# A change to a kernel

A Trainium2 kernel in raw Bass for eight cores. Each change is traced through the code before it is run; then its result is given, and at the end why.

## The inputs

From the reference program:

~~~python
kernel_name = 'mk_decoder_postln_d2_seqx_r4_b2f7f0'
~~~

The reference program's inputs, by name, type and shape, before any split over the cores:

~~~text
x: float32 [2, 1024, 256]
ctx_1024: float32 [2, 77, 256]
fside_1x16xSxS2_0: float32 [1, 16, 1024, 77]
mask_Bx1xSxS2_ik1: int32 [2, 1, 1024, 77]
L0_attn_gamma_h: float32 [256]
L0_attn_wq_h: float32 [256, 512]
L0_attn_wkv_h: float32 [256, 1024]
L0_attn_wo_h: float32 [512, 256]
L0_attn_ln_g: float32 [256]
L0_attn_ln_b: float32 [256]
L0_attn_wqkv_l: float32 [256, 1536]
L0_attn_wo_l: float32 [512, 256]
L0_attn_rt_q: float32 [256]
L0_attn_rt_kv: float32 [256]
L0_xattn_Wq: float32 [256, 256]
L0_xattn_bq: float32 [256]
L0_xattn_Wk: float32 [256, 256]
L0_xattn_bk: float32 [256]
L0_xattn_Wv: float32 [256, 256]
L0_xattn_bv: float32 [256]
L0_xattn_Wo: float32 [256, 256]
L0_ffn_fast_b: float32 [16, 16]
L0_ffn_w_fc: float32 [1024, 256]
L0_ffn_w_proj: float32 [256, 1024]
L0_ffn_u: float32 [1024, 16]
L0_ffn_v: float32 [16, 256]
L0_ffn_gate: float32 []
L1_attn_qkv_w: float32 [768, 256]
L1_attn_temperature: float32 [16, 1, 1]
L1_attn_proj_w: float32 [256, 256]
L1_attn_proj_b: float32 [256]
L1_xattn_w_out: float32 [256, 256]
L1_ffn_v_first: float32 [4, 512, 256]
L1_ffn_capital_shares: float32 [3]
L1_ffn_ln1_w: float32 [256]
L1_ffn_ln1_b: float32 [256]
L1_ffn_ln2_w: float32 [256]
L1_ffn_ln2_b: float32 [256]
L1_ffn_Wr: float32 [256, 256]
L1_ffn_Wv: float32 [256, 256]
L1_ffn_Wo: float32 [256, 256]
L1_ffn_Ws: float32 [256, 256]
L1_ffn_K_rwkv: float32 [2, 256, 1024]
L1_ffn_V_rwkv: float32 [2, 1024, 256]
L1_ffn_conf_rwkv: float32 [2, 256]
L1_ffn_W1: float32 [256, 256]
L1_ffn_W2: float32 [256, 256]
L1_ffn_W3: float32 [256, 256]
L1_ffn_conf_trans: float32 [256]
L1_ffn_w_diff: float32 [256]
L1_ffn_W_aff: float32 [256, 3]
L1_ffn_W_bridge: float32 [256, 256]
~~~

## The kernel

This version passes the check below. Parts that the changes do not touch are left out, as marked.

~~~python
from contextlib import ExitStack
import concourse.bass as bass
from concourse import mybir
F32 = mybir.dt.float32
FR = mybir.dt.float32r
BF16 = mybir.dt.bfloat16
I32 = mybir.dt.int32
ALU = mybir.AluOpType
ACT = mybir.ActivationFunctionType
AXX = mybir.AxisListType.X
P = 128
B, N, D = 2, 1024, 256
T = N // P
U = T // 2
DC = D // P
NC = 512
NH = N // NC
CORES = 8
CPB = CORES // B
NO = N // CPB
TO = NO // P
# ... lines 22 to 24 left out
PAIRS = H0 * DH // P
# ... lines 26 to 28 left out
WIN = 64
S2 = 77
HG = 4
HID = 1024
HT = HID // P
RANK = 16
LRK = 96
COMB = 6
ROWS = COMB * DK + 1
WP = PAIRS * (T + 2)
WD = WP // 2
LEAD = 3
# ... lines 41 to 46 stand in the diff
FIRST_CONSTS = 4
MASK_CONSTS = 6
CONSTS = 18
ONCE = 10
class Ring:
    def __init__(self, name, banks, full, free):
        self.name, self.banks, self.full, self.free = name, banks, full, free
    def bank(self, k):
        return self.banks[k % len(self.banks)]
def decoder(nc, a, out):
    ctx = ExitStack()
    with ctx:
# ... lines 59 to 62 left out
        X = sb("X", [T, D])
        with ExitStack() as space:
            OHT = space.enter_context(nc.sbuf_tensor("OHT", [P, NSEL // P, N], FR))
        XN = sb("XN", [T, D])
        XT = sb("XT", [2, DC, NP], FR)
        XO = sb("XO", [TO, D])
        XOT = sb("XOT", [DC, NO])
        quarter = sb("quarter", [U])
# ... lines 71 to 77 left out
        ident = sb("ident", [P])
        identb = sb("identb", [P], BF16)
        ones = sb("ones", [P])
# ... lines 81 to 128 left out
        W2P = overlay("W2P", 22016, [HT, D])
        W1P = overlay("W1P", 24064, [DC, HID])
        uW = overlay("uW", 18944, [HT, LRK])
# ... lines 132 to 134 left out
        SQ = overlay("SQ", 0, [NH, 2, HT, NC])
# ... lines 136 to 174 left out
        W2T, W1T = r(22016, HT, D), r(24064, DC, HID)
        sum1, sum2, sc1 = r(12288, HID), r(33280, D), r(12288, HID)
        above1, above2 = r(0, HID), r(26624, HT // 2, D)
        lr_v, lr_fb, lr_u = r(17408, D, parts=RANK), r(17664, RANK, parts=RANK), r(17920, HID, parts=RANK)
        lr_us, lr_z = r(21120, HT, RANK), r(21248, DC, RANK)
        sc1c, inv1c = r(21280, HT), r(21288, HT)
# ... lines 181 to 191 left out
        QS = R[:, 20480:20480 + 776 * 4].bitcast(BF16).rearrange("p (r s h c) -> p r s h c", r=2, s=2, h=H)
# ... lines 193 to 212 left out
        Vrw = r(24576, 2, HT, D)
# ... lines 214 to 218 left out
        He = r(0, 2, HT, NO)
        PS = ctx.enter_context(nc.psum_tensor("PS", [P, 8, 512], F32))
        bk = [PS[:, i, :] for i in range(8)]
        def ring(name, banks):
            return Ring(name, banks, sem(f"{name}_full"), sem(f"{name}_free"))
        A = ring("act_bank", [bk[i] for i in (0, 1, 2, 3)])
        V = ring("dve_bank", [bk[i] for i in (4, 5, 6, 7)])
        SR = ring("score_bank", [PS[:, i:i + 2, :] for i in (4, 6)])
        TR = ring("probT_bank", [bk[i] for i in (1, 2)])
        OR = ring("wout_bank", [bk[i] for i in (0, 3)])
        SS = ring("silu_bank", [PS[:, 2 * i:2 * i + 2, :] for i in range(3)])
        SO = ring("values_bank", [bk[6], bk[7]])
        S1 = ring("self_bank", [PS[:, 2 * i:2 * i + 2, :] for i in range(3)])
        O1 = ring("sout_bank", [bk[6]])
        R1 = ring("den_bank", [bk[7]])
# ... lines 234 to 253 left out
        qh_ready = sem("qh_ready")
# ... lines 255 to 261 left out
        ld_low = sem("ld_low")
# ... lines 263 to 272 left out
        xn_ready = sem("xn_ready")
# ... lines 274 to 279 left out
        e_norm = sem("e_norm")
# ... lines 281 to 302 left out
        ld_x = [sem(f"ld_x{u}") for u in range(U)]
        ld_bias = [sem("ld_bias0"), sem("ld_bias1")]
        marks = {}
# ... lines 306 to 314 left out
        class Eng:
# ... lines 316 to 322 left out
            def job(self, q):
                return self.n.get(q.name, 0)
            def bank(self, q):
                return q.bank(self.job(q) - 1)
            def take(self, q):
                self.n[q.name] = self.job(q) + 1
                return self.job(q)
            def claim(self, q):
                self.n[q.name] = self.job(q) + 1
                return self.job(q) > len(q.banks)
            def space(self, q):
                return self.job(q) - len(q.banks)
            def total(self, q, k=None):
                return self.job(q) if k is None else k
# ... lines 337 to 340 left out
            return v.unsqueeze(2).to_broadcast([P, H, n, DK])
        def heads(buf, i):
            return buf[:, D * i:D * i + D].rearrange("p (h d) -> p h d", h=H)
        @block.tensor
        def _(pe):
            mm = pe.matmul
            pe.wait_ge(const_ready, FIRST_CONSTS)
            g = Eng(pe)
            xn = [0]
            def accumulate(dst, pairs, first=True, last=True):
                for i, (lhsT, rhs) in enumerate(pairs):
                    ins = mm(dst, lhsT, rhs, start=(first and i == 0), stop=(last and i == len(pairs) - 1))
# ... lines 353 to 364 stand in the diff
                                           src[:, 2 * u + j, P * c:P * c + P], ident[:])
                ins.then_inc(q.full, 1)
# ... lines 367 to 376 stand in the diff
                ins.then_inc(A.full, 1)
            def xo(c, t):
                return XOT[:, c, P * t:P * t + P]
            def xt(i, c, t):
                return XT[:, i, c, PAD + P * t:PAD + P * t + P]
            def xh(i, c, n):
                return XT[:, i, c, PAD + NC * n:PAD + NC * n + NC]
            def project(w, rhs):
                return [pair for c in range(DC) for pair in split3(lambda i: w(i, c), lambda i: rhs(i, c))]
            def mark(name, q):
                marks.setdefault(name, []).append(g.job(q))
            def routes(k):
                for n in range(NH):
                    if g.claim(V):
                        pe.wait_ge(V.free, g.space(V))
                    accumulate(g.bank(V), [(rtb[:, k, c], xT0[:, c, NC * n:NC * n + NC]) for c in range(DC)]).then_inc(V.full, 1)
                mark("srow", V)
            def columns_of(k):
                pe.wait_ge(V.free, g.total(V, marks["srow"][k]))
                if g.claim(V):
                    pe.wait_ge(V.free, g.space(V))
                for t in range(T):
# ... lines 399 to 406 stand in the diff
            turn(2, XN, A)
            columns_of(0)
            turn(3, XN, A)
            for n in range(NH):
                pe.wait_ge(xt_ready, U // NH * (n + 1))
                for m in range(2 * PAIRS):
                    if n == 0 and m % PAIRS == 0:
                        if m:
                            routes(1)
                        pe.wait_ge(wqkv_split, m // PAIRS + 1)
                    if (n, m) == (1, 0):
                        columns_of(1)
# ... lines 419 to 429 left out
            mark("v1", V)
            banks = []
            for k in range(4):
# ... lines 433 to 435 left out
                banks.append(s)
            pe.wait_ge(xs_split, 1)
            for t in range(T):
                pe.wait_ge(oh_ready, (t + 1))
                for k in range(2):
                    for c in range(DC):
                        for i in range(2):
                            ins = mm(banks[2 * k + c][:, 0:NSEL], XS[:, i, t, P * c:P * c + P], OH[:, t % 4, k],
# ... lines 444 to 450 left out
                for h in range(2):
                    ins = pe.transpose(s[:, 256 * h + P * (t % 2):256 * h + P * (t % 2) + P],
                                       OH[:, t % 4, 0, P * h:P * h + P].bitcast(F32), ident[:])
                if t % 2 == 1:
                    ins.then_inc(A.full, 1)
                    mark("oh", A)
            pe.wait_ge(abs_sum, 2)
            for rhs in (sum1[:, 0:NC], sum1[:, NC:HID], sum2):
                if g.claim(A):
                    pe.wait_ge(A.free, g.space(A))
                mm(g.bank(A)[:, 0:rhs.shape[1]], ones[:], rhs, start=True, stop=True).then_inc(A.full, 1)
                mark("scale", A)
# ... lines 463 to 475 left out
            mark("hv", V)
# ... lines 477 to 479 left out
            def scores(k):
# ... lines 481 to 484 left out
                for j in range(2):
                    p = 2 * (k % 2) + j
                    if i >= T:
                        for e in range(2):
                            rows = slice(DH * e, DH * e + DH)
                            ins = mm(s[:, e, j], hqT[rows, p, P * (i - T):P * (i - T) + P], hk(p)[rows], start=True, stop=True)
                        continue
                    for w in range(2):
# ... lines 493 to 495 left out
                        for e in range(2):
                            rows = slice(DH * e, DH * e + DH)
                            ins = mm(s[WIN * w:WIN * w + WIN, e, j, lo:hi], qT[rows, p, q:q + WIN],
                                     kT[rows, p, P * i + lo:P * i + hi], start=True, stop=True)
                for w in range(2):
                    if k < 2:
                        blocks = [(0, 3 * WIN), (0,)][w]
                    else:
                        blocks = [(), (3 * WIN,) if i == T - 1 else ()][w]
                    for b in blocks:
                        for e in range(2):
                            ins = mm(s[WIN * w:WIN * w + WIN, e, :, b:b + WIN], identb[:, 0:WIN], unseen[:], start=True, stop=True)
# ... lines 508 to 517 stand in the diff
                                           E[:, i % 2, 2 * p + e, P * c:P * c + P], ident[:])
                ins.then_inc(TR.full, 1)
            def wout(k):
                i, p = k // PAIRS, k % PAIRS
                if p == 0:
                    if g.claim(OR):
                        pe.wait_ge(OR.free, g.space(OR))
                    wbank[0] = g.bank(OR)
                pe.wait_ge(TR.free, g.total(TR, k + 1))
                for c in range(2):
                    for e in range(2):
                        h = DH * (2 * p + e)
                        v = V1[:, i + c, h:h + DH] if i < T else hv[:, c, h:h + DH]
                        ins = mm(wbank[0][64 * e:64 * e + 64, P * p:P * p + P], v, PT[:, k % 3, 2 * e + c],
                                 start=(c == 0), stop=(c == 1))
                ins.then_inc(pt_used, 1)
            def project_context():
                pe.wait_ge(SR.free, WD)
                pe.wait_ge(ld_once, 16 * ONCE)
                pe.wait_ge(ld_ctx, 32)
                if g.claim(V):
                    pe.wait_ge(V.free, g.space(V))
                s = g.bank(V)
                for m in range(DC):
                    accumulate(s[:, P * m:P * m + S2], [(xw[:, 1, c, P * m:P * m + P], ctxT[:, c]) for c in range(DC)])
                accumulate(s[0:S2, 256:512], [(ctxT[:, c], xw[:, 2, c]) for c in range(DC)]).then_inc(V.full, 1)
            wbank = [None]
# ... lines 545 to 550 stand in the diff
                    continue
                for j in (2 * k, 2 * k + 1):
                    probs(j)
                    if j >= 1:
                        wout(j - 1)
            wout(WP - 1)
            pe.wait_ge(OR.free, g.total(OR))
            if g.claim(A):
                pe.wait_ge(A.free, g.space(A))
            s = g.bank(A)
            for h in range(2):
# ... lines 562 to 571 stand in the diff
                s = g.bank(V)
                for j in range(2):
                    t = 2 * u + j
                    accumulate(s[:, D * j:D * j + D],
                               [pair for p in range(PAIRS) for pair in split3(
                                   lambda i: (oTH, oTL)[i][:, p, P * t:P * t + P], lambda i: woP[:, i, p])], last=False)
                    if t == 0:
                        pe.wait_ge(A.free, g.total(A, marks["ho"][0]))
                    ins = accumulate(s[:, D * j:D * j + D],
                                     [(OHT[:, h, P * t:P * t + P], hoP[:, i, h]) for h in range(2) for i in range(2)], first=False)
# ... lines 582 to 608 stand in the diff
            for i in range(2):
                if g.claim(A):
                    pe.wait_ge(A.free, g.space(A))
                s = g.bank(A)
                for j in range(4):
                    ins = pe.transpose(s[0:LRK, P * j:P * j + P], uW[:, 4 * i + j].bitcast(F32), ident[:])
                ins.then_inc(A.full, 1)
            pe.wait_ge(kb_split, 1)
            slot = [None]
            def silu_scores(i):
                n = i // (2 * DC)
                units = []
                for k in (2 * i, 2 * i + 1):
                    if g.claim(SS):
                        pe.wait_ge(SS.free, g.space(SS))
                    units.append((g.bank(SS),) + pair_heads(k))
                for p, (w, q) in enumerate(((0, qH), (0, qL), (1, qH))):
                    for s, m, heads in units:
                        for e, j in enumerate(heads):
                            rows = slice(32 * (j // 2), 32 * (j // 2) + 32)
                            ins = mm(s[0:S2, e], kbP[rows, w, m, j], q[rows, m, NC * n:NC * n + NC], start=(p == 0), stop=(p == 2))
                        if p == 2:
                            ins.then_inc(SS.full, 1)
            def silu_out(i):
                if i % 2 == 0:
# ... lines 634 to 639 stand in the diff
                    for e, j in enumerate(heads):
                        c = 32 * (j // 2)
# ... lines 642 to 661 stand in the diff
                for j in range(2):
                    t = 2 * u + j
                    ins = accumulate(s[:, D * j:D * j + D], [(oTx[:, c, P * t:P * t + P], xw[:, 3, c]) for c in range(DC)])
# ... lines 665 to 680 stand in the diff
                    accumulate(s, [(W1P[:, c, P * m:P * m + P], xh(i, c, n)) for c in range(DC) for i in range(2)], last=False)
                    if m == 0:
                        pe.wait_ge(V.free, g.total(V, marks["z"][n]))
                    mm(s, uS[0:LRK, P * m:P * m + P], zS[0:LRK, NC * n:NC * n + NC], start=False, stop=True).then_inc(A.full, 1)
                    mark("relu", A)
            own_turned = []
            for u in range(U):
                if u == U - 1:
                    turn(0, X)
                if g.claim(V):
                    pe.wait_ge(V.free, g.space(V))
                s = g.bank(V)
                pe.wait_ge(sq_ready, (HT * (u // 2 + 1)))
                for j in range(2):
                    q = P * (2 * (u % 2) + j)
# ... lines 696 to 702 stand in the diff
                src = QS[:, i % 2, 1] if i < T else QS[:, i - T, 0]
                for hh in range(2):
                    if g.claim(A):
                        pe.wait_ge(A.free, g.space(A))
                    s = g.bank(A).bitcast(BF16)
                    for h in range(8):
                        ins = pe.transpose(s[0:ROWS, P * h:P * h + P], src[:, 8 * hh + h], identb[:])
                    ins.then_inc(A.full, 1)
                mark("split", A)
            def project_kv(t):
                pe.wait_ge(V.free, g.total(V, marks["turn"][t // 2 - U]))
                if g.claim(V):
                    pe.wait_ge(V.free, g.space(V))
                accumulate(g.bank(V), project(lambda i, c: xt(i, c, t), lambda i, c: wkv1P[:, i, c])).then_inc(V.full, 1)
                mark("qk", V)
            def project_q():
# ... lines 719 to 727 left out
                mark("qk", V)
            for t in range(T + TO + 2):
                if t < T:
                    project_kv(t)
                if t == T - 2:
                    pe.wait_ge(own_ready, 1)
                    turn_own(XO)
                    own_turned.append(g.job(A))
# ... lines 736 to 742 left out
            def self_scores(k):
# ... lines 744 to 747 left out
                for j in range(4):
                    h = 4 * hg + j
                    ins = mm(s[:, j], KT[0:ROWS, h, P * kt:P * kt + P], QT[0:ROWS, h], start=True, stop=True)
                ins.then_inc(S1.full, 1)
            def self_out(k):
                hg, kt = units[k]
                if kt == 0:
                    if g.claim(O1):
                        pe.wait_ge(O1.free, g.space(O1))
                    slot[0] = g.bank(O1)
                pe.wait_ge(S1.free, g.total(S1, k + 1))
                for j in range(4):
                    ins = mm(slot[0][32 * j:32 * j + 32, 0:NO], V32[:, kt, 4 * hg + j], Pb[:, k % 4, j],
# ... lines 761 to 763 left out
                mark("pb", S1)
            def spread(i):
# ... lines 766 to 768 left out
                mm(g.bank(R1)[:, 0:NO], selden[:], OS, start=True, stop=True).then_inc(R1.full, 1)
# ... lines 770 to 777 left out
            self_scores(1)
            for k in range(len(units)):
                if k + 2 < len(units):
                    self_scores(k + 2)
                self_out(k)
                if k % T == 2 and k > T:
                    spread(k // T - 1)
            assert len(units) % len(S1.banks) == 2
            g.claim(PJ)
            pe.wait_ge(S1.free, len(units) - 2)
            project_groups(0, 1)
            spread(HG - 1)
# ... lines 790 to 797 stand in the diff
            def cross_scores(t):
                for m in range(DC):
                    for hh in range(2):
                        if g.claim(V):
                            pe.wait_ge(V.free, g.space(V))
                        s = g.bank(V)
                        mm(s[:, 0:4 * S2], xo(m, t), kblk1[:, m, 4 * hh:4 * hh + 4].rearrange("p h k -> p (h k)"),
                           start=True, stop=True).then_inc(V.full, 1)
            def cross_probs(t, half):
                pe.wait_ge(sc_exp, 2 * t + half + 1)
                for i in (2 * half, 2 * half + 1):
                    if g.claim(A):
                        pe.wait_ge(A.free, g.space(A))
                    s = g.bank(A)
                    for h in range(4):
                        ins = pe.transpose(s[0:S2, P * h:P * h + P], SC[:, t, 4 * i + h], ident[:])
                    ins.then_inc(A.full, 1)
                mark("cp", A)
            def cross_values(t):
# ... lines 817 to 819 left out
                for h in range(H):
                    if h % 8 == 0:
                        pe.wait_ge(A.free, g.total(A, marks["cp"][2 * t + h // 8]))
                    m, j = h // 8, 32 * ((h % 8) // 2)
                    ins = mm(s[j:j + 32, P * m:P * m + P], vpad1[:, h], PTx[:, t, h], start=(h % 2 == 0), stop=(h % 2 == 1))
                ins.then_inc(V.full, 1)
                mark("ov", V)
            def turn_sums(t):
# ... lines 828 to 831 left out
                for c in range(DC):
                    ins = pe.transpose(s[:, P * c:P * c + P], RX[:, t, 8 * c:8 * c + 8].rearrange("p h d -> p (h d)"), ident[:])
                ins.then_inc(A.full, 1)
                mark("rt1", A)
# ... lines 836 to 840 left out
            cross_values(0)
            turn_sums(0)
            cross_probs(1, 1)
            cross_values(1)
            turn_sums(1)
            pe.wait_ge(ld_wout, 16)
            if g.claim(V):
                pe.wait_ge(V.free, g.space(V))
            s = g.bank(V)
            for j in range(TO):
                pe.wait_ge(V.free, g.total(V, marks["ov"][j]))
                ins = accumulate(s[:, D * j:D * j + D], [(oT1[:, c, P * j:P * j + P], w_out[:, c]) for c in range(DC)])
# ... lines 853 to 872 stand in the diff
                pe.wait_ge(A.free, g.space(A))
            state = g.bank(A)
            accumulate(state[:, 0:NO], [(w7[:, Ws, c, 0:P], own(c)) for c in range(DC)])
            pe.wait_ge(V.free, g.total(V))
            if g.claim(V):
                pe.wait_ge(V.free, g.space(V))
            s = g.bank(V)
            for j in range(TO):
                ins = accumulate(s[:, D * j:D * j + D], [(G[:, c, P * j:P * j + P], w7[:, Wo, c]) for c in range(DC)])
            ins.then_inc(V.full, 1)
            accumulate(state[:, NO:2 * NO], [(w7[:, Ws, c, P:2 * P], own(c)) for c in range(DC)]).then_inc(A.full, 1)
            mark("st", A)
# ... lines 885 to 899 stand in the diff
                    ins.then_inc(A.full, 1)
                    mark("expert_relu", A)
            if g.claim(V):
                pe.wait_ge(V.free, g.space(V))
            s = g.bank(V)
            for t in range(TO):
                ins = accumulate(s[:, 8 * t:8 * t + 7], [(xo(c, t), gatew[:, c, 0:7]) for c in range(DC)])
            ins.then_inc(V.full, 1)
            wide(V, W1, own)
            for x in range(2):
                pe.wait_ge(sq_ready, NH * HT + HT // 2 * (x + 1))
                if g.claim(V):
                    pe.wait_ge(V.free, g.space(V))
                s = g.bank(V)
                for j in range(TO):
                    ins = accumulate(s[:, D * j:D * j + D], [(He[:, x, k, P * j:P * j + P], Vrw[:, x, k]) for k in range(HT)])
                ins.then_inc(V.full, 1)
            mark("expert", V)
# ... lines 918 to 924 left out
            mark("end", V)
# ... lines 926 to 928 left out
        def _(sp):
            g = Eng(sp)
            for u in range(U):
                sp.dma_start(X[:, 2 * u:2 * u + 2], a["x"][256 * u:256 * u + 256, :].rearrange("(t p) d -> p t d", p=P)).then_inc(ld_x[u], 16)
# ... lines 933 to 938 left out
            for dst, src in (
# ... lines 940 to 949 left out
            ):
                sp.dma_start(dst, src).then_inc(ld_once, 16)
# ... lines 952 to 954 left out
            for dst, src in ((lr_v, a["v"]), (lr_u, a["uT"]), (lr_fb, a["fbT"])):
                sp.dma_start(dst, src).then_inc(ld_low, 16)
            sp.wait_ge(V.full, g.total(V, marks["l0"][0]))
            sp.dma_start(maskI, a["maskT"]).then_inc(ld_mask, 16)
            sp.wait_ge(SO.full, NH * DC)
# ... lines 960 to 976 left out
            sp.wait_ge(xn_ready, 4 * U + 5)
            sp.dma_start(out.rearrange("(t p) d -> p t d", p=P), XO[:]).then_inc(st_out, 16)
            sp.wait_ge(st_out, 16)
        @block.gpsimd
        def _(pool):
# ... lines 982 to 989 left out
            seq(pool.memset(ones[:], 1.0))
            seq(pool.memset(nhalf[:], -0.5))
            seq(pool.memset(ident[:], 0.0))
            sel(ident[:], ALU.not_equal, 1.0, 0, [[-1, P]], 1)
# ... lines 994 to 996 left out
            def rstd_unit(u=None, n=2):
                k = norm[0]
                norm[0] += 1
                u = k % U if u is None else u
                pool.wait_ge(ve_ready, (k + 1))
                pool.tensor_tensor(rstd[:, 2 * u:2 * u + n], ve[:, 2 * u:2 * u + n], nhalf[:, 0:n], ALU.pow).then_inc(rstd_ready, 1)
            for u in range(U):
# ... lines 1004 to 1031 left out
            pool.wait_ge(V.full, g.total(V, marks["srow"][1]))
# ... lines 1033 to 1039 left out
            for k in range(WD):
                pool.wait_ge(rs_ready, (k + 1))
                i, h = k // 2, 4 * (k % 2)
                pool.tensor_tensor(E[:, i % 2, h:h + 4], E[:, i % 2, h:h + 4],
                                         rs[:, i % 2, h:h + 4].unsqueeze(2).to_broadcast([P, 4, KEYS]), ALU.mult).then_inc(e_norm, 1)
                if k == 2:
                    pool.wait_ge(ld_wheavy, 64)
                    pool.wait_ge(V.full, g.total(V, marks["hv"][0]))
# ... lines 1048 to 1062 left out
            pool.wait_ge(TR.full, g.total(TR, WP))
# ... lines 1064 to 1066 left out
            for u in range(U):
# ... lines 1068 to 1071 left out
            for u in range(U):
                rstd_unit()
            pool.wait_ge(SO.full, NH * DC)
            pool.memset(projp, 0.0).then_inc(projp_zero, 1)
            pool.wait_ge(ld_wqkv1, 16)
            pool.wait_ge(A.full, g.total(A, marks["relu"][-1]))
# ... lines 1078 to 1081 left out
            for u in range(U):
# ... lines 1083 to 1093 left out
            pool.wait_ge(A.full, g.total(A, marks["split"][0]))
# ... lines 1095 to 1109 left out
            pool.tensor_tensor(XO[:], XO[:], XP, ALU.add).then_inc(x2_ready, 1)
            rstd_unit(0)
            assert norm[0] == 4 * U + 4, norm[0]
        @block.scalar
        def _(act):
# ... lines 1115 to 1131 left out
            def evac_T(u):
                k = turned[0]
                turned[0] += 1
                job = marks["turn"][U + k]
                act.wait_ge(V.full, job)
                act.activation(XT[:, 0, :, PAD + 256 * u:PAD + 256 * u + 256],
                               V.bank(job - 1).rearrange("p (c n) -> p c n", c=DC), ACT.Copy).then_inc(xth_ready, 1)
            def square(t):
                act.activation(junkq[:, t], X[:, t], ACT.Square, accum_out=ss0[:, t:t + 1]).then_inc(ss_ready, 1)
            def route_rows(k):
                if k:
                    act.wait_ge(V.free, g.total(V, marks["scol"][0]))
                for n in range(NH):
                    job = marks["srow"][k] - NH + 1 + n
                    act.wait_ge(V.full, job)
                    act.activation(Srow[:, k, NC * n:NC * n + NC], V.bank(job - 1), ACT.Copy).then_inc(V.free, 1)
# ... lines 1148 to 1152 left out
            for k in range(2):
                for c in range(DC):
                    ins = act.activation(rtb[:, k, c], ones[:], ACT.Copy, scale=cols[:, 14 + 2 * k + c:15 + 2 * k + c])
# ... lines 1156 to 1164 left out
            for u in range(U):
                act.wait_ge(ld_x[u], 16)
            act.wait_ge(const_ready, MASK_CONSTS)
            for n in range(NH):
# ... lines 1169 to 1179 left out
                if n == 0:
                    act.wait_ge(rn0_ready, 1)
                    for t in range(T):
                        act.activation(XS[:, 0, t], X[:, t], ACT.Copy, scale=rn0[:, t:t + 1]).then_inc(xs_high, 1)
            act.wait_ge(V.free, g.total(V, marks["scol"][1]))
            for t in range(T + 1):
                job = marks["scol"][1] + 1 + t
                act.wait_ge(V.full, job)
                act.activation(V1[:, t], V.bank(job - 1), ACT.Copy).then_inc(V.free, 1)
            act.wait_ge(V.full, g.total(V, marks["v1"][0]))
# ... lines 1190 to 1193 left out
            for u in range(U):
# ... lines 1195 to 1198 left out
            for _ in range(3):
# ... lines 1200 to 1230 left out
            for k in range(-LEAD, WD + 1):
                if k + LEAD < WD:
                    window_exp(k + LEAD)
# ... lines 1234 to 1241 left out
            for n in range(NH):
                for m in range(DC):
                    if n == 0 and m == DC - 1:
                        evac_T(2)
                        evac_T(3)
                    job = marks["q"][DC * n + m]
                    act.wait_ge(V.full, job)
                    act.activation(qH[:, m, NC * n:NC * n + NC], V.bank(job - 1), ACT.Identity,
                                   bias=cols[:, 6 + m:7 + m]).then_inc(qh_ready, 1)
            for i in range(2):
                act.wait_ge(A.full, g.take(A))
                act.activation(uS[0:LRK, 4 * P * i:4 * P * i + 4 * P], g.bank(A)[0:LRK], ACT.Copy).then_inc(A.free, 1)
            for k in range(SILU_UNITS):
                act.wait_ge(SS.full, g.take(SS))
# ... lines 1256 to 1269 stand in the diff
                        act.wait_ge(sq_ready, k - 3)
                    act.activation(hr[:, k % 4], g.bank(A), ACT.Relu, scale=sc1c[:, m:m + 1]).then_inc(A.free, 1)
                    act.wait_ge(A.free, g.total(A))
                    act.activation(SQ[:, n, 0, m], hr[:, k % 4], ACT.Square).then_inc(sqh_ready, 1)
            for u in range(U):
                evac_T(u)
            def squares(t):
                act.wait_ge(V.full, g.total(V, marks["qk"][t]))
                s = V.bank(marks["qk"][t] - 1)
                for w in range(1 if t < T else TO):
                    k = t + w
                    if k >= 2:
# ... lines 1282 to 1329 left out
            for x in range(2):
                for i in range(HT // 2):
# ... lines 1332 to 1336 left out
        def _(dve):
# ... lines 1338 to 1343 left out
            def stats(u, q=None, of=X, to=None, scale=None, again=False):
# ... lines 1345 to 1369 left out
            def normalise(u, dst, src=X):
                unit[0] += 1
                dve.wait_ge(rstd_ready, (unit[0]))
                for t in (2 * u, 2 * u + 1):
                    ins = ts(dst[:, t], src[:, t], mv[:, t, 0:1], rstd[:, t:t + 1], ALU.subtract, ALU.mult)
                ins.then_inc(xn_ready, 1)
            def normalise_both():
                unit[0] += 1
                dve.wait_ge(rstd_ready, unit[0])
                for dst, k in ((XN, 2), (XO, 0)):
                    for t in range(TO):
                        ins = ts(dst[:, t], XO[:, t], mv[:, t, 0:1], rstd[:, k + t:k + t + 1], ALU.subtract, ALU.mult)
                    ins.then_inc(xn_ready, 1)
            def scale_turned(u):
                dve.wait_ge(A.full, g.total(A, marks["turn"][u]))
                if u >= 2:
                    dve.wait_ge(xt_ready, u - 1)
                s = A.bank(marks["turn"][u] - 1).rearrange("p (c n) -> p c n", c=DC)
# ... lines 1388 to 1401 left out
            def norm_all(dst, q=None, loaded=False, before=None, after=None, scale=None):
                for u in range(U):
# ... lines 1404 to 1407 left out
                    if q is not None and u == U - 1:
                        split_T(0)
                    stats(u, q, scale=scale)
                    if q is not None and u == U - 1:
# ... lines 1412 to 1414 left out
                normalise(U - 1, dst)
# ... lines 1416 to 1420 left out
            for u in range(U):
                dve.wait_ge(ld_x[u], 16)
                stats(u)
                if u >= 1:
                    normalise(u - 1, XN)
            dve.wait_ge(ld_routes, 32)
            scale_turned(0)
            normalise(U - 1, XN)
            for u in range(1, U):
                low_scaled(u - 1)
                scale_turned(u)
            low_scaled(U - 1)
# ... lines 1433 to 1440 left out
            for k in range(2):
                for n in range(NH):
                    g.take(V)
                dve.wait_ge(V.full, g.take(V))
                if k:
                    dve.wait_ge(V.free, g.job(V) - 1)
# ... lines 1447 to 1459 left out
            for t in range(T):
                ins = stt(XS[:, 1, t], X[:, t], rn0[:, t:t + 1], XS[:, 0, t].bitcast(F32), ALU.mult, ALU.subtract)
# ... lines 1462 to 1468 left out
            for t in range(T):
                if t >= 4:
                    dve.wait_ge(A.full, g.total(A, marks["oh"][t // 2 - 2]))
# ... lines 1472 to 1489 left out
            for i, job in enumerate(marks["scale"]):
                dve.wait_ge(A.full, g.total(A, job))
                dve.wait_ge(A.free, g.total(A, job - 1))
                if i < NH:
                    ts(sc1[:, NC * i:NC * i + NC], A.bank(job - 1), 1.0 / D, 1e-5, ALU.mult, ALU.max).then_inc(A.free, 1)
                else:
                    ts(sc2[:], A.bank(job - 1)[:, 0:D], 1.0 / HID, 1e-5, ALU.mult, ALU.max).then_inc(A.free, 1)
            dve.wait_ge(A.free, g.total(A, marks["scale"][-1]))
            for c in range(DC):
                if c:
                    dve.wait_ge(ternary_ready, c)
                ternary(W1P[:, c], W1T[:, c], sc1, above1)
# ... lines 1502 to 1514 left out
            for k in range(-LEAD, WD):
                if k + LEAD < WD:
                    window_max(k + LEAD)
# ... lines 1518 to 1523 left out
                if 0 < k + LEAD <= WD:
                    window_sum(k + LEAD - 1)
# ... lines 1526 to 1542 left out
            s = A.bank(marks["ho"][0] - 1).rearrange("p (s d) -> p s d", s=2)
            tt(hoP[:, 1], s, hoP[:, 0].bitcast(F32), ALU.subtract).then_inc(A.free, 1)
            for h in range(2):
                if h:
                    dve.wait_ge(ternary_ready, 2 + h)
                rows = slice(HT // 2 * h, HT // 2 * h + HT // 2)
                ternary(W2P[:, rows], W2T[:, rows], sc2[:].unsqueeze(1).to_broadcast([P, HT // 2, D]), above2)
            def low_rank():
                job = marks["lr"][0]
                dve.wait_ge(lr_zero, 2)
                dve.wait_ge(A.full, g.total(A, job))
                s = A.bank(job - 1)
                done(dve.tensor_copy(sc1c, s[:, 0:HT]))
                done(dve.reciprocal(inv1c, sc1c))
                done(tt(lr_us, s[:, RANK:RANK * (HT + 1)].rearrange("p (m k) -> p m k", m=HT),
                        inv1c.unsqueeze(2).to_broadcast([P, HT, RANK]), ALU.mult))
                done(ts(lr_z, s[:, 160:160 + DC * RANK].rearrange("p (c k) -> p c k", c=DC), cols[:, 12:13], None, ALU.mult))
                high = uW[:, :, 0:64].rearrange("p m (b k) -> p m b k", b=2)[:, :, :, 0:RANK]
                done(dve.tensor_copy(high, lr_us.unsqueeze(2).to_broadcast([P, HT, 2, RANK])))
                tt(uW[:, :, 64:64 + RANK], lr_us, uW[:, :, 0:RANK].bitcast(F32), ALU.subtract).then_inc(us_ready, 1)
                zv = [zW[:, i].rearrange("p c (b k) -> p c b k", b=3)[:, :, :, 0:RANK] for i in range(2)]
                z = lr_z.unsqueeze(2).to_broadcast([P, DC, 3, RANK])
                dve.tensor_copy(zv[0], z).then_inc(A.free, 1)
                dve.wait_ge(A.free, g.total(A, job))
                tt(zv[1], z, zv[0].bitcast(F32), ALU.subtract).then_inc(lr_ready, 1)
            def z_low(n):
# ... lines 1569 to 1571 left out
                tt(zS[32:32 + RANK, cut], g.bank(V)[32:32 + RANK], zS[32:32 + RANK, cut].bitcast(F32), ALU.subtract).then_inc(V.free, 1)
# ... lines 1573 to 1580 left out
            norm_all(X, V, after=between_turns)
# ... lines 1582 to 1586 left out
            dve.wait_ge(mask_ready, 1)
            def heads_out(i):
                n, m = i // DC, i % DC
                dve.wait_ge(SO.full, g.take(SO))
                dve.tensor_copy(oTx[:, m, NC * n:NC * n + NC], g.bank(SO)).then_inc(SO.free, 1)
            for k in range(SILU_UNITS):
                n = k // (4 * DC)
                dve.wait_ge(SS.free, k + 1)
                tt(at(k), at(k), maskN[:, NC * n:NC * n + NC].unsqueeze(1).to_broadcast([S2, 2, NC]), ALU.mult).then_inc(masked, 1)
                if k % 4 == 3 and k > 4:
                    heads_out(k // 4 - 1)
            heads_out(NH * DC - 1)
# ... lines 1599 to 1605 stand in the diff
                dve.wait_ge(dve_step, g.steps())
                dve.wait_ge(sqh_ready, k + 1)
                tt(SQ[:, n, 1, m], sqf[:, k % 2], SQ[:, n, 0, m].bitcast(F32), ALU.subtract).then_inc(sq_ready, 1)
            norm_all(X, V, scale=sc2)
            for u in range(U):
                own_rows, rows = XO[:].rearrange("p t d -> p (t d)"), X[:, 2 * u:2 * u + 2].rearrange("p t d -> p (t d)")
                if u == 0:
                    ins = ts(own_rows, rows, quarter[:, 0:1], None, ALU.mult)
                else:
                    ins = stt(own_rows, rows, quarter[:, u:u + 1], own_rows, ALU.mult, ALU.add)
                if u < U - 1:
                    ins.then_inc(dve_step, g.step())
# ... lines 1618 to 1624 left out
            for t in range(T + 1):
# ... lines 1626 to 1628 left out
                if t < T:
                    if t >= 2:
                        dve.wait_ge(A.full, g.total(A, marks["split"][t - 2]))
# ... lines 1632 to 1661 left out
            stats(0, PJ, XO)
            normalise(0, XO, XO)
# ... lines 1664 to 1678 left out
            def cross_out(t):
                dve.wait_ge(V.full, g.take(V))
                dve.wait_ge(A.free, g.total(A, marks["rt1"][t]))
# ... lines 1682 to 1692 left out
            stats(0, V, XO, again=True)
            normalise_both()
            dve.wait_ge(xn_ready, 4 * U + 3)
            dve.wait_ge(A.free, g.total(A, marks["sg"][0]))
            dve.wait_ge(V.full, g.take(V))
            tt(G, g.bank(V).rearrange("p (m n) -> p m n", m=DC), SG, ALU.mult).then_inc(V.free, 1)
            stats(0, V, XO, XP)
            normalise(0, XN, XP)
# ... lines 1701 to 1726 left out
            for x in range(2):
                for i in range(HT // 2):
                    dve.wait_ge(A.free, g.total(A, marks["expert_relu"][HT // 2 * x + i]))
# ... lines 1730 to 1733 left out
            dve.wait_ge(A.free, g.total(A, marks["ss2"][0]))
# ... lines 1735 to 1737 left out
            for x in range(3):
# ... lines 1739 to 1742 left out
                else:
                    dve.wait_ge(V.free, g.total(V, g.job(V) - 1))
                for t in range(TO):
                    ins = stt(XO[:, t], s[:, t], cc[:, t, x:x + 1], XO[:, t], ALU.mult, ALU.add)
                ins.then_inc(V.free, 1)
            dve.wait_ge(V.free, g.total(V))
            stats(0, None, XO)
            normalise(0, XO, XO)
def kernel(**inputs):
# ... lines 1752 to 1759 left out
    shared = {
# ... lines 1761 to 1772 left out
        "capital": a("L1_ffn_capital_shares"), "Wr": a("L1_ffn_Wr"), "Wv": a("L1_ffn_Wv"),
# ... lines 1774 to 1778 left out
    for core in range(CORES):
        e, quarter = core // CPB, core % CPB
        own = slice(NO * quarter, NO * quarter + NO)
        laid = dict(shared)
        laid.update({
            "x": a("x")[e], "xT": a("x")[e].T, "ctx": a("ctx_1024")[e], "ctxT": a("ctx_1024")[e].T,
            "maskT": a("mask_Bx1xSxS2_ik1")[e, 0].T, "fside": a("fside_1x16xSxS2_0")[0, :, own],
# ... lines 1786 to 1795 left out
~~~

## The check

Each version is built for the chip and then run in the instruction-level simulator with its race detector on. The run must end, and the outputs must be finite and agree with the reference within bounds. A version can fail by a data race, a semaphore race, a deadlock, NaN or inf, wrong values, a read of memory that it has not written, or a refusal by the build. The simulator fills memory that was never written with NaN and refuses most reads of bytes that still belong to an earlier tile.

## Change 1, to the kernel above

~~~diff
--- before.py
+++ after.py
@@ -41,6 +41,7 @@
 SILU_PAIRS = ((0, 2), (4, 6), (1, 3), (5, 7))
 SILU_UNITS = NH * DC * 4
 AT_SLOTS = 6
+Z_AT = 5
 EXPERT = ("Wr", "Wv", "Wo", "Ws", "W1", "W2", "W3")
 NEG = -1.0e30
 EPS = 1.0e-5
@@ -353,12 +354,16 @@
                 return ins
             def split3(wide, moving):
                 return [(wide(0), moving(0)), (wide(0), moving(1)), (wide(1), moving(0))]
-            def turn(u, src, q=V):
+            def spin(n, s):
+                for _ in range(n):
+                    mm(s[:, 0:P], ones[:], ident[:], start=True, stop=True)
+            def turn(u, src, q=V, spins=0):
                 xn[0] += 1
-                pe.wait_ge(xn_ready, xn[0])
                 if g.claim(q):
                     pe.wait_ge(q.free, g.space(q))
                 s = g.bank(q)
+                spin(spins, s)
+                pe.wait_ge(xn_ready, xn[0])
                 for c in range(DC):
                     for j in range(2):
                         ins = pe.transpose(s[:, 256 * c + P * j:256 * c + P * j + P],
@@ -367,10 +372,13 @@
                 mark("turn", q)
             def await_turned():
                 pe.wait_ge(V.free, g.total(V, marks["turn"][-1]))
-            def turn_own(src):
+            def turn_own(src, ready=0, spins=0):
                 if g.claim(A):
                     pe.wait_ge(A.free, g.space(A))
                 s = g.bank(A)
+                if ready:
+                    spin(spins, s)
+                    pe.wait_ge(xn_ready, ready)
                 for c in range(DC):
                     for j in range(TO):
                         ins = pe.transpose(s[:, NO * c + P * j:NO * c + P * j + P], src[:, j, P * c:P * c + P], ident[:])
@@ -399,8 +407,9 @@
                     ins = pe.transpose(g.bank(V)[:, t:t + 1], Srow[0:1, k, P * t:P * t + P], ident[0:1, 0:1])
                 ins.then_inc(V.full, 1)
                 mark("scol", V)
-            turn(0, XN, A)
-            turn(1, XN, A)
+            turn(0, XN, A, spins=9)
+            turn(1, XN, A, spins=2)
+            spin(4, bk[4])
             pe.wait_ge(rtb_ready, 1)
             pe.wait_ge(ld_xT, 16)
             routes(0)
@@ -508,10 +517,12 @@
                 ins.then_inc(SR.full, 1)
             def probs(k):
                 i, p = k // PAIRS, k % PAIRS
-                pe.wait_ge(e_norm, k // 2 + 1)
                 if g.claim(TR):
                     pe.wait_ge(TR.free, g.space(TR))
                 s = g.bank(TR)
+                if k == WP - 4:
+                    spin(9, s)
+                pe.wait_ge(e_norm, k // 2 + 1)
                 for e in range(2):
                     for c in range(2):
                         ins = pe.transpose(s[:, P * (2 * e + c):P * (2 * e + c) + P],
@@ -545,6 +556,8 @@
             for k in range(-LEAD, WD):
                 if k == WD - 1:
                     project_context()
+                if k + LEAD == 2:
+                    spin(7, bk[3])
                 if k + LEAD < WD:
                     scores(k + LEAD)
                 if k < 0:
@@ -562,10 +575,23 @@
                 ins = accumulate(s[:, D * h:D * h + D], [(hqT[:, p, P * h:P * h + P], wo_h[:, p]) for p in range(PAIRS)])
             ins.then_inc(A.full, 1)
             mark("ho", A)
+            def low_rank_columns():
+                pe.wait_ge(ld_low, 48)
+                if g.claim(A):
+                    pe.wait_ge(A.free, g.space(A))
+                s = g.bank(A)
+                for m in range(HT):
+                    pe.transpose(s[:, m:m + 1], sc1[0:1, P * m:P * m + P], ident[0:1, 0:1])
+                    pe.transpose(s[:, RANK * (m + 1):RANK * (m + 2)], lr_u[:, P * m:P * m + P], ident[0:RANK, 0:RANK])
+                for c in range(DC):
+                    ins = mm(s[:, 160 + RANK * c:160 + RANK * (c + 1)], lr_v[:, P * c:P * c + P], lr_fb, start=True, stop=True)
+                ins.then_inc(A.full, 1)
+                mark("lr", A)
             pe.wait_ge(ot_low, T)
             pe.wait_ge(wo_split, PAIRS)
             for u in range(U):
                 if u == U - 1:
+                    low_rank_columns()
                     turn(0, X)
                 if g.claim(V):
                     pe.wait_ge(V.free, g.space(V))
@@ -582,27 +608,21 @@
                 ins.then_inc(V.full, 1)
             mark("l0", V)
             turn(1, X)
-            pe.wait_ge(ld_low, 48)
-            if g.claim(A):
-                pe.wait_ge(A.free, g.space(A))
-            s = g.bank(A)
-            for m in range(HT):
-                pe.transpose(s[:, m:m + 1], sc1[0:1, P * m:P * m + P], ident[0:1, 0:1])
-                pe.transpose(s[:, RANK * (m + 1):RANK * (m + 2)], lr_u[:, P * m:P * m + P], ident[0:RANK, 0:RANK])
-            for c in range(DC):
-                ins = mm(s[:, 160 + RANK * c:160 + RANK * (c + 1)], lr_v[:, P * c:P * c + P], lr_fb, start=True, stop=True)
-            ins.then_inc(A.full, 1)
-            mark("lr", A)
             pe.wait_ge(xw0_split, 1)
             for n in range(NH):
-                await_turned()
                 for m in range(DC):
                     if n == 0 and m == DC - 1:
                         turn(2, X)
                         turn(3, X)
+                    if m == 0:
+                        turns = g.job(V)
                     if g.claim(V):
                         pe.wait_ge(V.free, g.space(V))
                     s = g.bank(V)
+                    if n == 0 and m == 0:
+                        spin(8, s)
+                    if m == 0:
+                        pe.wait_ge(V.free, turns)
                     accumulate(s, project(lambda i, c: xw0[:, i, c, P * m:P * m + P], lambda i, c: xh(i, c, n))).then_inc(V.full, 1)
                     mark("q", V)
             pe.wait_ge(us_ready, 1)
@@ -634,6 +654,10 @@
                     if g.claim(SO):
                         pe.wait_ge(SO.free, g.space(SO))
                     slot[0] = g.bank(SO)
+                    if i == SILU_UNITS // 2 - 2:
+                        spin(6, slot[0])
+                if i == SILU_UNITS // 2 - 1:
+                    spin(3, SS.bank(2 * i - 1)[:, 0])
                 pe.wait_ge(masked, 2 * i + 2)
                 for k in (2 * i, 2 * i + 1):
                     m, heads = pair_heads(k)
@@ -642,20 +666,25 @@
                         ins = mm(slot[0][c:c + 32, :], vpad0[:, 8 * m + j], at(k)[:, e], start=(j % 2 == 0), stop=(j % 2 == 1))
                 if i % 2 == 1:
                     ins.then_inc(SO.full, 1)
+            pe.wait_ge(V.free, g.total(V, marks["q"][DC - 1]))
+            spin(3, V.bank(marks["q"][0] - 1))
             pe.wait_ge(A.free, g.total(A))
-            pe.wait_ge(V.free, g.total(V, marks["q"][DC - 1]))
             for i in range(SILU_UNITS // 2 + 2):
                 if i == 1:
                     pe.wait_ge(V.free, g.total(V))
+                    spin(5, SO.banks[0])
+                if i == 2:
+                    spin(4, SO.banks[1])
                 if i < SILU_UNITS // 2:
                     silu_scores(i)
                 if i >= 2:
                     silu_out(i - 2)
             pe.wait_ge(SS.free, g.total(SS))
+            spin(3, SS.banks[0][:, 0])
             pe.wait_ge(SO.free, g.total(SO))
             for u in range(U):
                 if u == U - 1:
-                    turn(0, X)
+                    turn(0, X, spins=3)
                 if g.claim(V):
                     pe.wait_ge(V.free, g.space(V))
                 s = g.bank(V)
@@ -665,16 +694,22 @@
                 ins.then_inc(V.full, 1)
             turn(1, X)
             pe.wait_ge(ternary_ready, 4)
-            for n in range(NH):
-                await_turned()
+            def low_rank_product(n):
                 if g.claim(V):
                     pe.wait_ge(V.free, g.space(V))
+                if n == 0:
+                    spin(8, g.bank(V))
+                await_turned()
                 accumulate(g.bank(V)[0:LRK], project(lambda i, c: zW[:, i, c], lambda i, c: xh(i, c, n))).then_inc(V.full, 1)
                 mark("z", V)
+            low_rank_product(0)
+            for n in range(NH):
                 for m in range(HT):
                     if n == 0 and m == 2:
                         turn(2, X)
                         turn(3, X)
+                    if n == 0 and m == Z_AT:
+                        low_rank_product(1)
                     if g.claim(A):
                         pe.wait_ge(A.free, g.space(A))
                     s = g.bank(A)
@@ -696,7 +731,7 @@
                     ins = accumulate(s[:, D * j:D * j + D], [(SQ[:, u // 2, i, k, q:q + P], W2P[:, k]) for k in range(HT) for i in range(2)])
                 ins.then_inc(V.full, 1)
             for u in range(1, U):
-                turn(u, X)
+                turn(u, X, spins=12 if u == 2 else 0)
             pe.wait_ge(wkv1_split, 2)
             def split_T(i):
                 pe.wait_ge(qs_ready, (i + 1))
@@ -790,8 +825,7 @@
             project_groups(1, HG - 1)
             project_groups(HG - 1, HG)
             pe.wait_ge(S1.free, g.total(S1))
-            pe.wait_ge(xn_ready, 4 * U + 1)
-            turn_own(XO)
+            turn_own(XO, ready=4 * U + 1, spins=14)
             pe.wait_ge(A.free, g.total(A))
             pe.wait_ge(PJ.free, g.total(PJ))
             pe.wait_ge(kv1_ready, 2 + DC)
@@ -853,20 +887,22 @@
             ins.then_inc(V.full, 1)
             mark("cross", V)
             Wr, Wv, Wo, Ws, W1, W2, W3 = range(7)
-            def wide(q, w, src):
+            def wide(q, w, src, spins=0):
+                turned_own = g.job(A)
                 if g.claim(q):
                     pe.wait_ge(q.free, g.space(q))
                 s = g.bank(q)
+                if spins:
+                    spin(spins, s)
+                    pe.wait_ge(A.free, turned_own)
                 for m in range(DC):
                     ins = accumulate(s[:, NO * m:NO * m + NO], [(w7[:, w, c, P * m:P * m + P], src(c)) for c in range(DC)])
                 ins.then_inc(q.full, 1)
             def own(c):
                 return XOT[:, c]
-            pe.wait_ge(xn_ready, 4 * U + 2)
-            turn_own(XN)
+            turn_own(XN, ready=4 * U + 2, spins=15)
             pe.wait_ge(ld_w7, 16 * 7)
-            pe.wait_ge(A.free, g.total(A))
-            wide(A, Wr, own)
+            wide(A, Wr, own, spins=4)
             mark("sg", A)
             wide(V, Wv, own)
             if g.claim(A):
@@ -885,15 +921,17 @@
             pe.wait_ge(A.free, g.total(A, marks["st"][0]))
             wide(A, W2, lambda c: ST[:, c])
             mark("ss2", A)
-            pe.wait_ge(xn_ready, 4 * U + 4)
-            turn_own(XN)
-            pe.wait_ge(A.free, g.total(A))
+            turn_own(XN, ready=4 * U + 4, spins=2)
+            turned_own = g.job(A)
             pe.wait_ge(ld_exp, 64)
             for x in range(2):
                 for i in range(HT // 2):
                     if g.claim(A):
                         pe.wait_ge(A.free, g.space(A))
                     s = g.bank(A)
+                    if (x, i) == (0, 0):
+                        spin(4, s)
+                        pe.wait_ge(A.free, turned_own)
                     for j in range(2):
                         m = 2 * i + j
                         ins = accumulate(s[:, NO * j:NO * j + NO], [(Krw[:, x, c, P * m:P * m + P], own(c)) for c in range(DC)])
@@ -1256,14 +1294,18 @@
                 act.activation(at(k), g.bank(SS)[0:S2], ACT.Silu, scale=DK ** -0.5).then_inc(SS.free, 1)
             evac_T(0)
             evac_T(1)
-            for n in range(NH):
+            def z_evac(n):
                 job = marks["z"][n]
                 act.wait_ge(V.full, job)
                 act.activation(zS[0:LRK, NC * n:NC * n + NC], V.bank(job - 1)[0:LRK], ACT.Copy).then_inc(z_high, 1)
+            z_evac(0)
+            for n in range(NH):
                 for m in range(HT):
                     if n == 0 and m == 2:
                         evac_T(2)
                         evac_T(3)
+                    if n == 0 and m == Z_AT:
+                        z_evac(1)
                     act.wait_ge(A.full, g.take(A))
                     k = HT * n + m
                     if k >= 4:
@@ -1599,7 +1641,7 @@
             norm_all(X, V, after=lambda: z_low(0))
             for k in range(NH * HT):
                 n, m = k // HT, k % HT
-                if k == HT:
+                if k == Z_AT:
                     z_low(1)
                 dve.wait_ge(A.free, g.total(A, marks["relu"][k]))
                 tt(sqf[:, k % 2], hr[:, k % 4], hr[:, k % 4], ALU.mult).then_inc(dve_step, g.step())
~~~

### Trace

1. The hunks in order.
 - `Z_AT = 5`.
 - `spin(n, s)` is added: n matmuls of `ones` by `ident` into `s[:, 0:P]`. `turn` and `turn_own` claim, spin, then wait on `xn_ready`.
 - The first turns spin in A banks, then `spin(4, bk[4])`.
 - `probs` moves its `e_norm` wait after the TR claim and spins at k = WP-4.
 - `spin(7, bk[3])` comes before `scores(2)`.
 - `low_rank_columns()` moves ahead of the last `turn(0, X)` of the l0 loop.
 - The q loop replaces `await_turned()` by `turns = g.job(V)` and a V.free wait, with a spin in the claimed bank.
 - The silu part gets spins in SO and SS banks, one in `V.bank(marks["q"][0] - 1)`, and two waits change places.
 - The z product for n = 1 moves into the n = 0 relu loop at m = 5 (PE, ACT, DVE).
 - `turn(2, X)`, `turn_own` and `wide` get spins, and the experts' first job gets one with a `turned_own` wait.

2. Operands of `spin`. Both are fp32 [128,128] in SBUF and the output is 128 fp32 columns of one bank, which is legal for TensorE. The first PE line is `pe.wait_ge(const_ready, FIRST_CONSTS)` with 4. The printed pool sequence writes ones, nhalf, ident, then the `sel` on ident, which is four. The body of `seq` is left out, but the old first transposes already needed ident, the last of the four. A spin uses start=True, so it clears the bank's written-bits and overwrites 128 columns. It is harmless only in a bank whose contents nobody still needs.

3. Spins after a claim. In `turn`, `turn_own`, `probs`, `wide` and the q loop, s is the bank just claimed behind `q.free >= job - len(banks)`, so its last job in that ring is evacuated. Moving `xn_ready` or `e_norm` behind the claim keeps both waits ahead of the transposes. `bk[4]` is V's first bank, and no V job has been claimed at that point. These close.

4. `spin(7, bk[3])` runs at k = -1, before any `wout`. Bank 3 was last used by an A job. Whether PE has waited for that job rests on lines that are left out. It stays undecided and carries no weight.

5. `low_rank_columns` earlier. It is still the A job right after "ho", so the A numbering is unchanged. It reads `sc1`, whose writes increment A.free. PE passed `pe.wait_ge(A.free, g.total(A, marks["ho"][0]))` at t = 0, and DVE frees "ho" after those writes, so the read is ordered. `lr_u`, `lr_v` and `lr_fb` are covered by `ld_low` 48. The wait ahead of that DMA is in left-out lines.

6. The q loop. Let q[0] be V job J. At n = 0, m = 1 come `turn(2, X)` and `turn(3, X)`, both with default q=V: jobs J+1 and J+2. Then q[1] is J+3. At n = 1, q[2] is J+4 and q[3] is J+5. At n = 0 `turns` is J-1, the job of `turn(1)`, as before. At n = 1 `turns` is J+3, stricter than the old J+2. It asks only for the release of q[1], a job already issued, and nothing printed makes that release depend on q[2]. This closes.

7. The spin before the silu loop:
`pe.wait_ge(V.free, g.total(V, marks["q"][DC - 1]))`
`spin(3, V.bank(marks["q"][0] - 1))`
DC is 2, so the wait is V.free >= J+3. The spin's bank is `banks[(J-1) % 4]`. V has four banks, so J+4 has index J+3, and (J+3) % 4 = (J-1) % 4. Question: is this the bank of q[2], and is q[2] evacuated? It is the bank of q[2], since the two turns between q[0] and q[1] use up the ring. The wait stops one short of J+4. It is also already met when q[2] is issued, because step 6 made n = 1 wait for J+3, so it adds nothing.

8. Could another PE wait order it? Between q[2] and the spin stand q[3]'s claim (V.free >= J+1), `us_ready` 1, two A claims for the uW transposes, and `kb_split` 1. `us_ready` comes from `low_rank`, which needs only the lr job. Each A claim looks four jobs back. The setter of `kb_split` is left out; its name concerns the context keys, and nothing printed ties it to q[2]. ACT reads q[2] in `act.activation(qH[:, m, ...], V.bank(job - 1), ...)`, incrementing `qh_ready`, and PE does not wait on that here. ACT's uS copies follow all four qH reads, so `A.free, g.total(A)` would cover the ACT read, but that wait now follows the spin. The full `V.free, g.total(V)` comes only at i == 1.

9. Consequence. q[2] is a live projection with its V.free not awaited, and the spin rewrites columns 0 to 127 on all partitions of its bank. TensorE's program order covers only its own writes. The Trainium skill's PSUM page says two engines on one bank and quadrant at once collide, and that the guard must be a semaphore by bank. Nothing shown provides it, so PE's write and the reads of q[2] are unordered. A later reader would take ones·ident results as queries of n = 1.

10. The silu spins. SILU_UNITS is 16, so i = 6 spins in the SO bank just claimed. At i = 7 the bank is `SS.bank(13)`, index 1, PSUM bank 2. Units 14 and 15 use indices 2 and 0. `silu_out(6)` waited for masked >= 14, and DVE raises that after SS.free >= 14, so unit 13 has been read. The spins in `SO.banks[0]` and `[1]` follow the full V.free wait, and SO has no job before `silu_out(0)`. `SS.banks[0]` follows SS.free total. All close.

11. The z move. V order stays z0, turn 2, turn 3, z1. ACT calls `z_evac(1)` at m = 5, after `evac_T(3)` at m = 2, and DVE calls `z_low(1)` at k = 5. PE issues z1 before relu job 5, so no cycle appears: ACT needs z1's V.full, and z1 needs turn 3 freed, which does not need relu job 5. zS columns for n = 1 are disjoint from those n = 0 reads. Its use at n = 1 waits on `marks["z"][1]`.

12. Tail spins. `turn_own(XO, ready=4 * U + 1, spins=14)` writes an A bank (0 to 3) after S1.free total. PJ's banks are left out. In `wide` and the experts, `turned_own` is taken before the claim and covers the turned XOT. The printed lines show no fault.

13. Weighing. The one fault on printed lines is the spin into `V.bank(marks["q"][0] - 1)`: that bank already belongs to q[2], and the wait covers only up to q[1]. The remaining doubt is whether `kb_split`, set in unseen lines, happens to follow q[2]'s release. Wrong values could follow, but the unordered access is met first, so the forecast is a data race in PSUM.

Verdict before the run: it fails with a data race (chance of passing: 13 in 100).

### Result

The version failed with a data race.

~~~text
PsumBankConflict: PSUM bank conflict (core 0): Activation READ(PS) and the earlier PE WRITE(PS) both use PSUM bank 4, partitions 0-31, and nothing orders them: the earlier instruction is PE instruction #1023 and engine Activation is only synchronized with PE instructions through #1006.
Prior Instruction I-1327 :  PE Matmult out=[dt.float32@PS_set+2048:[[4096, 128], [1, 128]]] in=[dt.float32@ident_set:[[128, 128], [1, 128]], dt.float32@ones_set:[[128, 128], [1, 128]]] start_tensor_calc=True stop_tensor_calc=True tile_size=(128, 128) tile_position=(0, 0) 
Current Instruction I-3405 : ACT Activation wait:S[dve_bank_full]>=33 out=[dt.float32r@qH_set+512:[[2048, 128], [1, 512]]] in=[dt.float32@PS_set+2048:[[4096, 128], [1, 512]], dt.float32@cols_set+6:[[32, 128], [1, 1]], 1, 0] func=ActivationFunctionType.Identity  update:S[qh_ready]++1
~~~

## Trying a fix

Steps 7 to 9 found it: `dve_bank_full` >= 33 on the ACT read is q[2], so J = 29; PE #1023 is a spin in `V.bank(28)`, PSUM bank 4. The repair needs a bank whose last job the preceding wait covers: q[1]'s, job 32, bank 7.

~~~diff
--- before.py
+++ after.py
@@ -668,5 +668,5 @@
                     ins.then_inc(SO.full, 1)
             pe.wait_ge(V.free, g.total(V, marks["q"][DC - 1]))
-            spin(3, V.bank(marks["q"][0] - 1))
+            spin(3, V.bank(marks["q"][DC - 1] - 1))
             pe.wait_ge(A.free, g.total(A))
             for i in range(SILU_UNITS // 2 + 2):
~~~

The wait for V.free >= 32 now covers the last job of the bank that the spin writes; q[2] and q[3] lie in banks 4 and 5. Bank 7 is next written as `SO.banks[1]`, by PE itself, after the full V.free wait. No count changes and no wait is added, so no new deadlock arises. The remaining risk is a later spin or the moved z product, which the first race may have hidden; the printed lines show no fault there. Chance of passing: 85 in 100.

The patched version passed the check.

The run confirms that a spin in the second q job's bank, behind the existing wait, leaves nothing that the check reports; it was not run on a chip. The patch cures the fault, adds no wait and keeps all three spins in the same place. It gives up nothing of the change. The other spins and the moved z product passed only together with it, so no hunk is proven alone. The lines that release the q jobs are left out, so that V.free >= 32 also means that ACT has read the second q job rests on unprinted code; the passing run bears it out.

## Why change 1 failed

The deciding rule, from the Trainium skill's PSUM page and the message, is that two engines on one bank and quadrant need a semaphore between them. ACT's wait on V.full orders the matmuls that produced the job, not the PE writes issued after it.

Before the change, PE wrote nothing into that bank between the third q job and `pe.wait_ge(V.free, g.total(V))` at i == 1. The silu scores of i = 0 lie in banks 0 to 3, and those of i = 1, the first to reach banks 4 and 5, follow that wait.

A chip would be exposed too: the page says that a collision raises `PSUM_COLLISION` and gives readers wrong data, and a spin that lands first overwrites columns 0 to 127. Not run on a chip.

The trace in hindsight. The forecast was right. Steps 7 and 9 decided it and hold: the spin's bank "is the bank of q[2]" and the wait "stops one short of J+4".

Step 8's remark that `low_rank` "needs only the lr job" is too narrow, since the printed code also has `dve.wait_ge(lr_zero, 2)`; the message shows that no such wait ordered the pair. Step 8 also left open the setter of `kb_split`, which is not printed; the message settles that doubt, since it finds nothing ordering the pair. Step 4 left `spin(7, bk[3])` open on left-out lines, and step 2 leaned on the unseen body of `seq`. The patched version keeps both and passed, so the check objected to neither there. No second fault showed.

To carry over. When a filler matmul is put into a ring bank named by an old job number, count every later job of that ring, turns included, and of any other ring that shares the bank, and check that PE's waits ahead of the filler cover the last job holding that bank.
